# A change to a kernel

A Trainium2 kernel in raw Bass. Each change is traced through the code before it is run; then its result is given, and at the end why.

## The inputs

From the reference program:

~~~python
kernel_name = 'mk_pixart_seq_d4_seqx_r8_9d4382'
~~~

The reference program's inputs, by name, type and shape:

~~~text
x: float32 [16, 56, 128]
cond_1024: float32 [16, 128]
ctx_1024: float32 [16, 1500, 128]
L0_xcond_ln_gamma: float32 [128]
L0_xcond_ln_beta: float32 [128]
L0_xcond_Wq: float32 [128, 128]
L0_xcond_Wk: float32 [128, 128]
L0_xcond_Wv: float32 [128, 128]
L0_xcond_router_W: float32 [384, 3]
L0_xcond_router_b: float32 [3]
L0_xcond_e_w1: float32 [3, 384, 256]
L0_xcond_e_b1: float32 [3, 256]
L0_xcond_e_w2: float32 [3, 256, 128]
L0_xcond_e_b2: float32 [3, 128]
L0_xcond_gate_w1: float32 [384, 128]
L0_xcond_gate_b1: float32 [128]
L0_xcond_gate_w2: float32 [128, 128]
L0_xcond_gate_b2: float32 [128]
L0_xcond_out_w: float32 [128, 128]
L0_xcond_out_b: float32 [128]
L1_xcond_Wq: float32 [128, 128]
L1_xcond_bq: float32 [128]
L1_xcond_Wkv: float32 [128, 256]
L1_xcond_bkv: float32 [256]
L1_xcond_Wp: float32 [128, 128]
L1_xcond_bp: float32 [128]
L1_xcond_Wss_q: float32 [128, 256]
L1_xcond_bss_q: float32 [256]
L1_xcond_Wss_kv: float32 [128, 256]
L1_xcond_bss_kv: float32 [256]
L2_xcond_W_mod: float32 [128, 768]
L2_xcond_b_mod: float32 [768]
L2_xcond_W_qkv: float32 [128, 384]
L2_xcond_b_qkv: float32 [384]
L2_xcond_W_proj: float32 [128, 128]
L2_xcond_b_proj: float32 [128]
L2_xcond_W_qc: float32 [128, 128]
L2_xcond_b_qc: float32 [128]
L2_xcond_W_kvc: float32 [128, 256]
L2_xcond_b_kvc: float32 [256]
L2_xcond_W_cproj: float32 [128, 128]
L2_xcond_b_cproj: float32 [128]
L2_xcond_W_mlp1: float32 [128, 512]
L2_xcond_b_mlp1: float32 [512]
L2_xcond_W_mlp2: float32 [512, 128]
L2_xcond_b_mlp2: float32 [128]
L3_xcond_ln1_g: float32 [128]
L3_xcond_ln1_b: float32 [128]
L3_xcond_aff1_w: float32 [128, 256]
L3_xcond_aff1_b: float32 [256]
L3_xcond_ln2_g: float32 [128]
L3_xcond_ln2_b: float32 [128]
L3_xcond_aff2_w: float32 [128, 256]
L3_xcond_aff2_b: float32 [256]
L3_xcond_sa_qw: float32 [128, 128]
L3_xcond_sa_qb: float32 [128]
L3_xcond_sa_kw: float32 [128, 128]
L3_xcond_sa_kb: float32 [128]
L3_xcond_sa_vw: float32 [128, 128]
L3_xcond_sa_vb: float32 [128]
L3_xcond_sa_ow: float32 [128, 128]
L3_xcond_sa_ob: float32 [128]
L3_xcond_ca_qw: float32 [128, 128]
L3_xcond_ca_qb: float32 [128]
L3_xcond_ca_kw: float32 [128, 128]
L3_xcond_ca_kb: float32 [128]
L3_xcond_ca_vw: float32 [128, 128]
L3_xcond_ca_vb: float32 [128]
L3_xcond_ca_ow: float32 [128, 128]
L3_xcond_ca_ob: float32 [128]
L3_xcond_ffn_w1: float32 [128, 512]
L3_xcond_ffn_b1: float32 [512]
L3_xcond_ffn_w2: float32 [512, 128]
L3_xcond_ffn_b2: float32 [128]
~~~

## The kernel

This version passes the check below. Parts that the changes do not touch are left out, as marked.

~~~python
from contextlib import ExitStack
import concourse.bass as bass
from concourse import mybir
F32 = mybir.dt.float32
F16 = mybir.dt.float16
ALU = mybir.AluOpType
ACT = mybir.ActivationFunctionType
AX = mybir.AxisListType
B, T, D = 16, 56, 128
S = 1500
C = 12
KC = S // C
NT = 3
TC = C // NT
TK = S // NT
NH, DH = 16, 8
HG = 4
NG = NH // HG
GW = HG * T
# ... lines 20 to 24 left out
E = 3
# ... lines 26 to 37 stand in the diff
NORMS = [0, 2, 2, 2, 0, 0, 0, 2, 2, 2, 0, 0]
# ... lines 39 to 44 stand in the diff
    "L0_xcond_router_W",
# ... lines 46 to 67 left out
NM = 14
def build(nc, x, cond, ctx, w, out, layers=4):
    with ExitStack() as stack:
        sems = {}
        def sem(name):
            if name not in sems:
                sems[name] = stack.enter_context(nc.semaphore(name))
            return sems[name]
        def sb(name, shape, dt=F32):
            return stack.enter_context(nc.sbuf_tensor(name, shape, dt))
        PS = stack.enter_context(nc.psum_tensor("PS", [128, 8, 512], F32))
        W = {}
# ... lines 80 to 100 left out
        ident = sb("ident", [128, 128])
# ... lines 102 to 105 left out
        mask = sb("mask", [128, HG])
# ... lines 107 to 113 left out
        mod = sb("mod", [128, NM, B])
        X = sb("X", [128, R])
        A = [sb(f"A{i}", [128, R]) for i in range(10)]
        CEN, SQ, STD, XH = A[0], A[1], A[2], A[3]
        OALL = sb("OALL", [128, R])
        cx = sb("cx", [KC, 2, C, D])
        cxT = sb("cxT", [128, S])
        v_sb = sb("v_sb", [KC, 2, C, D])
# ... lines 122 to 129 left out
        norm_b = sb("norm_b", [KC, 2, 2, C])
        mod_b = sb("mod_b", [128, 2, 2])
        k_hi = sb("k_hi", [128, S], F16)
        k_lo = sb("k_lo", [128, S], F16)
        k_st = sb("k_st", [128, 2, NG, S], F16)
# ... lines 135 to 140 left out
        msplit = sb("msplit", [PW, NP, 3], F16)
# ... lines 142 to 147 stand in the diff
        ql_all = q_parts[:, 2 * R:4 * R].bitcast(F16).rearrange("p (b h t) -> p b h t", b=B, h=HG)
# ... lines 149 to 163 left out
        pT_b = A[8][0:T, :]
# ... lines 165 to 180 stand in the diff
                both((b, 0, b % 2, b), (b + 1, (b + 1) // 4, (b + 1) % 2, (b + 1) % 4))
            with eng.Fori(1, B // 4) as i:
# ... lines 183 to 185 left out
        def pipeline(eng, first, body):
            def at(b, i=None):
                return (b, b // 2, b % 2) if i is None else (2 * i + b, i + b // 2, b % 2)
            first()
            for b in range(2):
                body(*[at(b + k) for k in range(4)])
            with eng.Fori(1, B // 2 - 2) as i:
                for b in range(2):
                    body(*[at(b + k, i) for k in range(4)])
            for b in range(B - 4, B):
                body(*[at(b + k) if b + k < B else None for k in range(4)])
        def ge_ahead(pe, *waits):
            values = [(name, v if isinstance(v, int) else pe.snap(v)) for name, v in waits]
# ... lines 199 to 204 stand in the diff
            return PS[:, 2 * k:2 * k + 2, 0:HR]
        def halves(t):
            return t.rearrange("p (u r) -> p u r", u=2) if isinstance(t, bass.AP) else t[:, :].rearrange("p (u r) -> p u r", u=2)
        def by_batch(t):
            return t[:, :].rearrange("p (b t) -> p b t", b=B)
# ... lines 210 to 212 left out
        def cross_of(layer):
            if layer == 1:
                return dict(n=0, norm=0, mod=True, kw=W["L1_xcond_Wkv"][:, 0, 0:D], vw=W["L1_xcond_Wkv"][:, 0, D:2 * D],
                            kb=col("L1_xcond_bkv", 0), vb=col("L1_xcond_bkv", 1),
                            ow=W["L1_xcond_Wp"][:, 0, :], ob=col("L1_xcond_bp"))
            if layer == 2:
                return dict(n=1, norm=1, mod=False, kw=W["L2_xcond_W_kvc"][:, 0, 0:D],
                            vw=W["L2_xcond_W_kvc"][:, 0, D:2 * D],
                            kb=col("L2_xcond_b_kvc", 0), vb=col("L2_xcond_b_kvc", 1),
                            ow=W["L2_xcond_W_cproj"][:, 0, :], ob=col("L2_xcond_b_cproj"))
            return dict(n=2, norm=None, mod=False, kw=W["L3_xcond_ca_kw"][:, 0, :], vw=W["L3_xcond_ca_vw"][:, 0, :],
                        kb=col("L3_xcond_ca_kb"), vb=col("L3_xcond_ca_vb"),
                        ow=W["L3_xcond_ca_ow"][:, 0, :], ob=col("L3_xcond_ca_ob"))
        CROSS_Q = {
# ... lines 227 to 252 left out
        def _(sp):
# ... lines 254 to 259 left out
            for layer in range(layers):
                n0 = B * (layer - 1)
                def load(batch):
                    b, i, p = batch
                    if layer == 1 and isinstance(b, int) and b < 2:
                        ge(sp, "ev_ready", B - 3 + b)
                        ge(sp, "bn_done", B - 3 + b)
                    else:
                        ge(sp, "cxT_ready", NT * (n0 + b - 1))
                    sp.dma_start(cx[:, p, :, :], ctx[bass.ds(b, 1)].rearrange("o (p c) d -> (o p) c d", p=KC))\
                      .then_inc(sem(f"cx_loaded{p}"), 16)
# ... lines 271 to 275 left out
                if layer == 0:
# ... lines 277 to 287 left out
                    with sp.Fori(1, B // 4) as i:
# ... lines 289 to 294 stand in the diff
                    ge(sp, f"q_mx_loaded{p}", 16 * (B // 2) * (layer - 1))
                for g in range(NG):
                    for c, src in enumerate((qh_all, ql_all, qh_all)):
                        sp.dma_start(q_all[32 * c:32 * c + 32, g, :, :],
                                     src[32 * g:32 * g + 32, :, :, :].rearrange("p b h t -> p b (h t)"))\
                          .then_inc(sem("q_stacked"), 16)
                sp.wait_ge(sem("q_stacked"), 16 * 3 * NG * layer)
# ... lines 302 to 305 left out
                def q_scores(batch):
                    ge(sp, "scores_ready", C * (n0 + batch[0] - 1))
                    q_for(batch, q_st, "q_loaded")
# ... lines 309 to 332 stand in the diff
                        stack(following, 1)
                        q_scores(following)
                    if behind:
                        q_max(behind)
# ... lines 337 to 344 stand in the diff
              .then_inc(sem("stored"), 16)
            sp.wait_ge(sem("stored"), 16)
        @block.gpsimd
        def _(pool):
            pool.memset(ident[:, :], 0.0).then_inc(sem("ident_zero"), 1)
            pool.memset(mean_w[:, :], 1.0 / D).then_inc(sem("consts"), 1)
# ... lines 351 to 373 left out
            def self_copies(layer):
                s = SELF[layer][0]
                def copies(batch):
                    b, i, p = batch
                    ge(pool, "ss_ready", B * s + b - 1)
                    pool.tensor_tensor(qm_b[:, p, :, :], rows_of(A[5], b).unsqueeze(1).to_broadcast([128, NH, T]),
                                       mask16[:, :].unsqueeze(2).to_broadcast([128, NH, T]), ALU.mult)\
                        .then_inc(sem("self_copied"), 1)
                    pool.tensor_copy(xn_b[:, p, :], rows_of(A[4], b)).then_inc(sem("self_copied"), 1)
                    pool.tensor_copy(kk_b[:, p, :], rows_of(A[6], b)).then_inc(sem("self_copied"), 1)
                ge(pool, "self_qkv", s + 1)
                ge(pool, "dve_consts", 2 + HG)
                copies((0, 0, 0))
                copies((1, 0, 1))
# ... lines 388 to 394 stand in the diff
                    b, i, p = batch
                    if cr["norm"] is not None:
                        ge(pool, "cx_normed", n0 + b - 1)
                        pool.tensor_copy(norm_b[:, p, 0, :], mean_all[:, bass.ds(b, 1), :].rearrange("p o c -> p (o c)"))\
                            .then_inc(sem("norm_copied"), 1)
                        pool.tensor_copy(norm_b[:, p, 1, :],
                                         rstd_all[:, cr["norm"], bass.ds(b, 1), :].rearrange("p o c -> p (o c)"))\
                            .then_inc(sem("norm_copied"), 1)
                    if cr["mod"]:
# ... lines 404 to 425 stand in the diff
# ... lines 426 to 438 left out
            act.activation(A[4][:, :], XH[:, :], ACT.Identity, scale=col("L0_xcond_ln_gamma"),
                           bias=col("L0_xcond_ln_beta")).then_inc(sem("nx_done"), 1)
# ... lines 441 to 474 left out
            def l0_last(b):
                copy_probs(b, 0)
# ... lines 477 to 482 stand in the diff
                    ge(act, "rstd_done", 1)
                act.activation(std_all[:, :, :], var_all[:, :, :], ACT.Sqrt, bias=eps[0:KC, k:k + 1])\
# ... lines 485 to 488 left out
            for k in range(2 * E + 1):
                bias = col("L0_xcond_e_b1", k) if k < 2 * E else col("L0_xcond_gate_b1")
# ... lines 491 to 493 left out
# ... lines 494 to 540 stand in the diff
                        if c in SLOT_MISC:
# ... lines 542 to 568 stand in the diff
                    ge(act, "ffn_hid_ready", (layer - 2) * 4 + k + 1)
                    act.activation(halves(A[5 + k]), pair(k), f[4], bias=col(f[1], k)).then_inc(sem("ffn_hid_done"), 1)
# ... lines 571 to 587 left out
        def _(pe):
# ... lines 589 to 685 left out
            def l0_last(b):
# ... lines 687 to 692 stand in the diff
# ... lines 693 to 699 left out
            for k in range(2 * E + 1):
# ... lines 701 to 712 left out
                if k >= 2 and k % 2 == 0:
                    e = k // 2 - 1
# ... lines 715 to 721 stand in the diff
            def cross(layer):
                cr = cross_of(layer)
                n0 = B * cr["n"]
                wq_, _, src, signal = CROSS_Q[layer]
# ... lines 726 to 729 left out
                linear(pair(2), [wq_], [half_of(src)], "cq_ready")
# ... lines 731 to 770 stand in the diff
# ... lines 771 to 787 left out
                def values(batch, c):
# ... lines 789 to 791 left out
                    if c % TC == 0:
                        ge(pe, "v_done", NT * (n0 + b) + c // TC + 1)
# ... lines 794 to 808 stand in the diff
                    ge(pe, "exp_done", n - 1)
# ... lines 810 to 812 left out
                    lo, _ = SC_BANKS[c % 2]
                    for g in range(NG):
                        last = mm(PS[0:KC, lo + g // 2, (g % 2) * GW:(g % 2) * GW + GW], k_st[0:ROWS, p, g, c * KC:(c + 1) * KC],
# ... lines 816 to 825 stand in the diff
                def attend(batch, following, behind, _):
                    u = 0
                    for c in range(C):
# ... lines 829 to 833 left out
                        if c in SLOT_MISC:
                            of_next, k = SLOT_MISC[c]
                            if following if of_next else behind:
                                misc(following if of_next else behind, k)
                        if c:
# ... lines 839 to 857 stand in the diff
                ge(pe, "self_qkv", s + 1)
                def front(batch):
                    b, i, p = batch
                    n = B * s + b
                    ge(pe, "self_copied", 3 * (n + 1))
                    ge(pe, "sv_done", n)
                    mm(PS[0:T, 6, 0:D], xn_b[:, p, :], wts[2], start=True, stop=True).then_inc(sem("sv_ready"), 1)
                    ge(pe, "ss_shifted", n - 1)
                    for rb in range(NP):
                        last = mm(PS[0:PW, 2 * p, rb * T:(rb + 1) * T],
                                  qm_b[:, p, 2 * rb:2 * rb + 2, :].rearrange("p h t -> p (h t)"),
                                  kk_b[:, p, :], start=True, stop=True)
                    last.then_inc(sem("ss_ready"), 1)
# ... lines 871 to 878 left out
                def values(batch):
# ... lines 880 to 882 left out
                    for g in range(NG):
                        mm(PS[32 * g:32 * g + 32, 7, 0:GW], vv_b[:, p, 32 * g:32 * g + 32],
                           pT_b[:, g * GW:(g + 1) * GW], start=True, stop=True, skip_group_check=True)
                    for g in range(NG):
# ... lines 887 to 900 stand in the diff
# ... lines 901 to 927 left out
        def _(dve):
            chain = [0]
            def then(instruction):
                chain[0] += 1
                instruction.then_inc(sem("dve_chain"), 1)
                dve.wait_ge(sem("dve_chain"), chain[0])
# ... lines 934 to 944 left out
            dve.tensor_copy(ident16[:, :], ident[:, :]).then_inc(sem("dve_consts"), 1)
            dve.tensor_reduce(mask16[:, :], ident[:, :].rearrange("p (h d) -> p h d", h=NH), AX.X, ALU.add)\
               .then_inc(sem("dve_consts"), 1)
# ... lines 948 to 951 left out
                   .then_inc(sem("dve_consts"), 1)
# ... lines 953 to 1033 left out
                keep_stats(n)
# ... lines 1035 to 1040 stand in the diff
                dve.reciprocal(rstd_all[:, k, :, :], std_all[:, :, :]).then_inc(sem("rstd_done"), 1)
# ... lines 1042 to 1051 left out
            for e in range(E):
                dve.tensor_tensor(A[e][:, :], A[e][:, :], A[3][:, :], ALU.subtract).then_inc(sem("router_shifted"), 1)
# ... lines 1054 to 1056 left out
            then(dve.reciprocal(A[3][:, :], A[3][:, :]))
# ... lines 1058 to 1063 stand in the diff
                if k >= 2 and k % 2 == 0:
# ... lines 1065 to 1070 stand in the diff
                         if e else
                         dve.tensor_scalar(halves(A[6]), pair(3), 0.5, col("L0_xcond_e_b2", e), ALU.mult, ALU.add))
                    if e == 0:
                        dve.tensor_tensor(A[6][:, :], A[6][:, :], A[0][:, :], ALU.mult).then_inc(sem("expert_done"), 1)
                    else:
                        then(dve.tensor_tensor(A[9][:, :], A[9][:, :], A[e][:, :], ALU.mult))
                        dve.tensor_tensor(A[6][:, :], A[6][:, :], A[9][:, :], ALU.add).then_inc(sem("expert_done"), 1)
# ... lines 1078 to 1083 left out
            dve.scalar_tensor_tensor(out=X[:, :], in0=A[8][:, :], scalar=0.5, in1=X[:, :],
                                     op0=ALU.mult, op1=ALU.add).then_inc(sem("x0"), 1)
            dve.wait_ge(sem("x0"), 1)
            def cross(layer):
                cr = cross_of(layer)
                n0 = B * cr["n"]
                _, qb, _, _ = CROSS_Q[layer]
                ge(dve, "cq_ready", layer)
                dve.tensor_scalar(halves(A[7]), pair(2), qb, QSCALE, ALU.add, ALU.mult).then_inc(sem("cq_done"), 1)
# ... lines 1093 to 1126 stand in the diff
                    ge(dve, "max_ready", UNITS * (n0 + b) + u + 1)
# ... lines 1128 to 1145 left out
                                    PS[96:99, MX_BANK:MX_BANK + 2, 0:HR]).then_inc(sem("shift_done"), 1)
# ... lines 1147 to 1153 stand in the diff
                    dve.wait_ge(sem("attn_read"), n + 1)
# ... lines 1155 to 1157 left out
                    dve.reciprocal(orec[:, :], osum[:, 1, :]).then_inc(sem("orec_done"), 1)
# ... lines 1159 to 1170 stand in the diff
                        unit((0, 0, 0), u)
                    shift((0, 0, 0))
                def attend(batch, following, behind, third):
# ... lines 1174 to 1194 left out
                dve.wait_ge(sem("attn_out"), n0 + B)
                dve.tensor_scalar(A[5][:, :], OALL[:, :], cr["vb"], None, ALU.add).then_inc(sem("attn_all"), 1)
                ge(dve, "co_ready", layer)
                done = {1: "x1", 2: "x2_cross", 3: "x3_cross"}[layer]
                dve.scalar_tensor_tensor(out=halves(X), in0=pair(0), scalar=cr["ob"], in1=halves(X),
                                         op0=ALU.add, op1=ALU.add).then_inc(sem(done), 1)
# ... lines 1201 to 1210 stand in the diff
                    ge(dve, "ss_ready", n + 1)
                    sc = PS[0:PW, 2 * p, 0:HR].rearrange("p (k t) -> p k t", k=NP)
                    dve.tensor_reduce(s_mx[:, :], sc, AX.X, ALU.max)\
                       .then_inc(sem("ss_max"), 1)
                    ge(dve, "spT_ready", n - 1)
                    dve.wait_ge(sem("ss_max"), n + 1)
                    dve.tensor_tensor(s_sh[:, p, :, :], sc, s_mx[:, :].unsqueeze(2).to_broadcast([PW, NP, T]),
                                      ALU.subtract).then_inc(sem("ss_shifted"), 1)
                def back(batch):
# ... lines 1220 to 1228 left out
                    dve.wait_ge(sem("so_sum"), n + 1)
# ... lines 1230 to 1239 stand in the diff
                if layer == 2:
                    then(dve.tensor_scalar(halves(A[7]), pair(0), ob, None, ALU.add))
                    then(dve.tensor_tensor(by_batch(A[7]), by_batch(A[7]), spread(GATE_A), ALU.mult))
                    dve.tensor_tensor(X[:, :], X[:, :], A[7][:, :], ALU.add).then_inc(sem("x2_self"), 1)
# ... lines 1244 to 1291 left out
    for name, value in inputs.items():
# ... lines 1293 to 1299 left out
~~~

## The check

Each version is built for the chip and then run in the instruction-level simulator with its race detector on. The run must end, and the outputs must be finite and agree with the reference within bounds. A version can fail by a data race, a semaphore race, a deadlock, NaN or inf, wrong values, a read of memory that it has not written, or a refusal by the build. The simulator fills memory that was never written with NaN and refuses most reads of bytes that still belong to an earlier tile.

## Change 1, to the kernel above

~~~diff
--- before.py
+++ after.py
@@ -26,12 +26,14 @@
 DFF = 4 * D
 ROWS = 99
 UNITS = NP * NT
-LOOPS = B // 2 - 1
 SC_BANKS = ((0, 2), (2, 4))
 MX_BANK = 4
 PV_BANK = 6
 MISC_BANK = 7
 MISC = [("T", 0), ("T", 1), ("T", 2), ("K", 0), ("K", 1), ("K", 2), ("V", 0), ("V", 1), ("V", 2)]
+AHEAD = [(0, k) for k in range(9)] + [(1, k) for k in range(8)]
+PEELED = 6
+DENSE_BANK, SELF_BANK = 0, 1
 SLOT_MISC = {0: (True, 8), 1: (False, 0), 2: (False, 1), 3: (False, 2), 4: (False, 3), 5: (False, 4),
              6: (False, 5), 7: (False, 6), 10: (False, 7)}
 MAXES = [2, 3, 3, 3, 2, 2, 2, 2, 2, 3, 0, 0]
@@ -39,6 +41,8 @@
 SHIFT_SLOT = 10
 PIECES = ((0, 2 * TK), (2 * TK, S))
 PIECE_OF = (0, 0, 1)
+RUNS = [(0, 2, 4), (3, 5, 7), (6, 8, 10), (9, 10, 12), (11, 11, 12)]
+ADDS = sum(last > first for first, last, _ in RUNS)
 STACKED = 16 * 3 * NG
 WEIGHTS = [
     "L0_xcond_Wq", "L0_xcond_Wk", "L0_xcond_Wv", "L0_xcond_gate_w1", "L0_xcond_gate_w2", "L0_xcond_out_w",
@@ -142,6 +146,7 @@
         sel = sb("sel", [128, 2, HG, T])
         osum = sb("osum", [128, 2, T])
         orec = sb("orec", [128, T])
+        run_sum = [t[0:KC, :] for t in A[8:10]]
         q_parts = sb("q_parts", [128, 4 * R])
         probs = q_parts[0:KC, 0:3 * R].rearrange("p (n r) -> p n r", n=3)
         qh_all = q_parts[:, 0:2 * R].bitcast(F16).rearrange("p (b h t) -> p b h t", b=B, h=HG)
@@ -165,16 +170,18 @@
         def ge(eng, name, value=1):
             if not (isinstance(value, int) and value <= 0):
                 eng.wait_ge(sem(name), value)
-        def batches(eng, first, both, last, peel=False):
+        def batches(eng, first, both, last):
             first((0, 0, 0))
-            if peel:
-                both((0, 0, 0), (1, 0, 1), True)
-                both((1, 0, 1), (2, 1, 0), True)
-            with eng.Fori(1 if peel else 0, LOOPS) as i:
-                both((2 * i, i, 0), (2 * i + 1, i, 1), True)
-                both((2 * i + 1, i, 1), (2 * i + 2, i + 1, 0), True)
-            both((B - 2, B // 2 - 1, 0), (B - 1, B // 2 - 1, 1), False)
+            for b in range(PEELED):
+                both((b, b // 2, b % 2), (b + 1, (b + 1) // 2, (b + 1) % 2), AHEAD[3 * b:3 * b + 3])
+            with eng.Fori(PEELED // 2, B // 2 - 1) as i:
+                both((2 * i, i, 0), (2 * i + 1, i, 1), [])
+                both((2 * i + 1, i, 1), (2 * i + 2, i + 1, 0), [])
+            both((B - 2, B // 2 - 1, 0), (B - 1, B // 2 - 1, 1), [])
             last((B - 1, B // 2 - 1, 1))
+        def ahead(misc, steps, bank):
+            for b, k in steps:
+                misc((b, 0, b), k, bank)
         def l0_batches(first, both, last, eng):
             first((0, 0, 0, 0))
             for b in range(3):
@@ -199,6 +206,18 @@
             pe.wait_ge(sem("ident_done"), 1)
             for name, v in values:
                 ge(pe, name, v)
+        def added(b, k):
+            of = [last - first for first, last, _ in RUNS]
+            return sum(of) * b + sum(of[:k])
+        def ring_waits(b, c):
+            if c < 3:
+                b, c = b - 1, c + C
+            c -= 3
+            k = [i for i, run in enumerate(RUNS) if run[0] <= c <= run[1]][0]
+            first, last, _ = RUNS[k]
+            if first == last:
+                return [("sums_done", b + 1)]
+            return [("run_added", added(b, k) + max(c - first, 1))]
         def rows_of(t, b):
             return t[:, bass.ds(b * T, T)]
         def pair(k):
@@ -289,6 +308,22 @@
                         for r in range(4):
                             load0(4 * i + r, r)
                     continue
+                def stack(batch, piece):
+                    b, i, p = batch
+                    n = n0 + b
+                    lo, hi = PIECES[piece]
+                    ge(sp, "v_ready", NT * n + (1, NT)[piece])
+                    for g in range(NG):
+                        for c, src in enumerate((k_hi, k_hi, k_lo)):
+                            sp.dma_start(k_st[32 * c:32 * c + 32, p, g, lo:hi], src[32 * g:32 * g + 32, lo:hi])\
+                              .then_inc(sem(f"k_stacked{piece}"), 16)
+                load((0, 0, 0))
+                load((1, 0, 1))
+                stack((0, 0, 0), 0)
+                load((2, 1, 0))
+                stack((0, 0, 0), 1)
+                stack((1, 0, 1), 0)
+                load((3, 1, 1))
                 ge(sp, "q_split", layer)
                 for p in range(2):
                     ge(sp, f"q_loaded{p}", 16 * (B // 2) * (layer - 1))
@@ -309,24 +344,10 @@
                 def q_max(batch):
                     ge(sp, "max_ready", UNITS * (n0 + batch[0] - 1))
                     q_for(batch, q_mx, "q_mx_loaded")
-                def stack(batch, piece):
-                    b, i, p = batch
-                    n = n0 + b
-                    lo, hi = PIECES[piece]
-                    ge(sp, "v_ready", NT * n + (1, NT)[piece])
-                    for g in range(NG):
-                        for c, src in enumerate((k_hi, k_hi, k_lo)):
-                            sp.dma_start(k_st[32 * c:32 * c + 32, p, g, lo:hi], src[32 * g:32 * g + 32, lo:hi])\
-                              .then_inc(sem(f"k_stacked{piece}"), 16)
                 def first():
                     q_max((0, 0, 0))
                     q_scores((0, 0, 0))
                     q_max((1, 0, 1))
-                    stack((0, 0, 0), 0)
-                    load((2, 1, 0))
-                    stack((0, 0, 0), 1)
-                    stack((1, 0, 1), 0)
-                    load((3, 1, 1))
                 def attend(batch, following, behind, third):
                     b, i, p = batch
                     if following:
@@ -337,8 +358,6 @@
                         stack(behind, 0)
                         if not (isinstance(b, int) and b + 4 >= B):
                             load((b + 4, i + 2, p))
-                load((0, 0, 0))
-                load((1, 0, 1))
                 pipeline(sp, first, attend)
             sp.wait_ge(sem("rows_out"), 2)
             sp.dma_start(out.rearrange("b t d -> (b t) d").rearrange("(k p) d -> p k d", p=PW), xrows[:, :, :])\
@@ -388,7 +407,7 @@
                 with pool.Fori(1, B // 2) as i:
                     for p in range(2):
                         copies((2 * i + p, i, p))
-            def cross_copies(layer):
+            def cross_copies(layer, rest):
                 cr = cross_of(layer)
                 n0 = B * cr["n"]
                 def copies(batch):
@@ -404,22 +423,44 @@
                         ge(pool, "cxT_done", NT * (b - 1))
                         pool.tensor_copy(mod_b[:, p, :], mod[:, KV_SCALE:KV_SHIFT + 1, bass.ds(b, 1)]
                                          .rearrange("p k o -> p (k o)")).then_inc(sem("mod_copied"), 1)
-                if cr["norm"] is None:
+                if not rest:
+                    if layer == 1:
+                        ge(pool, "rstd_done", 2)
+                    if cr["norm"] is not None:
+                        copies((0, 0, 0))
+                        copies((1, 0, 1))
                     return
-                if layer == 1:
-                    ge(pool, "rstd_done", 2)
-                copies((0, 0, 0))
-                copies((1, 0, 1))
-                with pool.Fori(1, B // 2) as i:
-                    for p in range(2):
-                        copies((2 * i + p, i, p))
+                def attend(batch, following, behind, third):
+                    b, i, p = batch
+                    if behind and cr["norm"] is not None:
+                        copies(behind)
+                    k = 0
+                    for first, last, _ in RUNS:
+                        if first == last:
+                            continue
+                        n = ADDS * (n0 + b) + k
+                        chunks = C * (n0 + b) + first
+                        ge(pool, "exp_done", chunks + 2)
+                        ge(pool, "run_read", n - 1)
+                        acc = run_sum[k % 2]
+                        for c in range(first + 1, last + 1):
+                            if c > first + 1:
+                                ge(pool, "exp_done", chunks + c - first + 1)
+                                ge(pool, "run_added", added(n0 + b, k) + c - first - 1)
+                            pool.tensor_tensor(acc, probs[:, first % 3, :] if c == first + 1 else acc, probs[:, c % 3, :],
+                                               ALU.add).then_inc(sem("run_added"), 1)
+                        k += 1
+                pipeline(pool, lambda: None, attend)
             if layers > 1:
-                cross_copies(1)
+                cross_copies(1, False)
+                cross_copies(1, True)
             if layers > 2:
+                cross_copies(2, False)
                 self_copies(2)
-                cross_copies(2)
+                cross_copies(2, True)
             if layers > 3:
                 self_copies(3)
+                cross_copies(3, True)
         @block.scalar
         def _(act):
             for name in FIRST_WEIGHTS:
@@ -477,6 +518,34 @@
                 copy_probs(b, 1)
                 copy_evidence(b)
             l0_batches(l0_first, l0_both, l0_last, act)
+            def preparation(layer):
+                cr = cross_of(layer)
+                n0 = B * cr["n"]
+                def misc(batch, k, bank=MISC_BANK):
+                    b, i, p = batch
+                    n = n0 + b
+                    kind, t = MISC[k]
+                    if kind == "T":
+                        ge(act, "cxT_ready", NT * n + t + 1)
+                        dst = cxT[:, TK * t:TK * t + TK]
+                        if cr["mod"]:
+                            if t == 0:
+                                ge(act, "mod_copied", b + 1)
+                            act.activation(dst, PS[:, bank, 0:TK], ACT.Identity, scale=mod_b[:, p, 0:1],
+                                           bias=mod_b[:, p, 1:2]).then_inc(sem("cxT_done"), 1)
+                        else:
+                            act.activation(dst, PS[:, bank, 0:TK], ACT.Copy).then_inc(sem("cxT_done"), 1)
+                    elif kind == "K":
+                        ge(act, "k_ready", NT * n + t + 1)
+                        ge(act, f"k_stacked{PIECE_OF[t]}", STACKED * n)
+                        act.activation(k_hi[:, TK * t:TK * t + TK], PS[:, bank, 0:TK], ACT.Identity, bias=cr["kb"])\
+                           .then_inc(sem("k_hi_done"), 1)
+                    else:
+                        ge(act, "v_ready", NT * n + t + 1)
+                        act.activation(v_sb[:, p, TC * t:TC * t + TC, :],
+                                       PS[0:KC, bank, :].rearrange("p (c d) -> p c d", c=TC), ACT.Copy)\
+                           .then_inc(sem("v_done"), 1)
+                return misc
             ge(act, "stats_done", B)
             for k in range(2):
                 if k == 1:
@@ -494,47 +563,29 @@
                 act.activation(halves(A[7]), pair(1 + k % 2), ACT.Identity, bias=bias).then_inc(sem("hid_z"), 1)
                 act.activation(halves(A[8]), pair(1 + k % 2), ACT.Tanh, bias=half[:, k:k + 1], scale=0.5)\
                    .then_inc(sem("hid_tanh"), 1)
+                if layers > 1:
+                    ahead(preparation(1), AHEAD[3 * k:3 * k + 3], DENSE_BANK)
             ge(act, "gate_ready")
             act.activation(halves(A[7]), pair(0), ACT.Tanh, bias=half[:, 7:8], scale=0.25).then_inc(sem("gate_tanh"), 1)
             def cross(layer):
                 cr = cross_of(layer)
                 n0 = B * cr["n"]
+                misc = preparation(layer)
+                ge(act, "cq_done", layer)
+                ge(act, "q_stacked", 16 * 3 * NG * (layer - 1))
+                ge(act, "dve_consts", 2 + HG)
+                for h in range(HG):
+                    act.activation(qh_all[:, :, h, :], by_batch(A[7]), ACT.Copy, scale=mask[:, h:h + 1])\
+                       .then_inc(sem("q_high"), 1)
                 ge(act, "q_stacked", 16 * 3 * NG * layer)
-                def misc(batch, k):
-                    b, i, p = batch
-                    n = n0 + b
-                    kind, t = MISC[k]
-                    if kind == "T":
-                        ge(act, "cxT_ready", NT * n + t + 1)
-                        dst = cxT[:, TK * t:TK * t + TK]
-                        if cr["mod"]:
-                            if t == 0:
-                                ge(act, "mod_copied", b + 1)
-                            act.activation(dst, PS[:, MISC_BANK, 0:TK], ACT.Identity, scale=mod_b[:, p, 0:1],
-                                           bias=mod_b[:, p, 1:2]).then_inc(sem("cxT_done"), 1)
-                        else:
-                            act.activation(dst, PS[:, MISC_BANK, 0:TK], ACT.Copy).then_inc(sem("cxT_done"), 1)
-                    elif kind == "K":
-                        ge(act, "k_ready", NT * n + t + 1)
-                        ge(act, f"k_stacked{PIECE_OF[t]}", STACKED * n)
-                        act.activation(k_hi[:, TK * t:TK * t + TK], PS[:, MISC_BANK, 0:TK], ACT.Identity, bias=cr["kb"])\
-                           .then_inc(sem("k_hi_done"), 1)
-                    else:
-                        ge(act, "v_ready", NT * n + t + 1)
-                        act.activation(v_sb[:, p, TC * t:TC * t + TC, :],
-                                       PS[0:KC, MISC_BANK, :].rearrange("p (c d) -> p c d", c=TC), ACT.Copy)\
-                           .then_inc(sem("v_done"), 1)
-                def first():
-                    for k in range(len(MISC)):
-                        misc((0, 0, 0), k)
-                    for k in range(len(MISC) - 1):
-                        misc((1, 0, 1), k)
                 def attend(batch, following, behind, _):
                     b, i, p = batch
                     for c in range(C):
                         n = C * (n0 + b) + c
                         ge(act, "scores_ready", n + 1)
                         ge(act, "pv_done", n - 2)
+                        for wait, value in ring_waits(n0 + b, c):
+                            ge(act, wait, value)
                         lo, hi = SC_BANKS[c % 2]
                         act.activation(probs[:, c % 3, :].rearrange("p (u r) -> p u r", u=2), PS[0:KC, lo:hi, 0:HR],
                                        ACT.Exp).then_inc(sem("exp_done"), 1)
@@ -542,27 +593,38 @@
                             of_next, k = SLOT_MISC[c]
                             if following if of_next else behind:
                                 misc(following if of_next else behind, k)
-                pipeline(act, first, attend)
+                pipeline(act, lambda: None, attend)
             def self_attention(layer):
                 s = SELF[layer][0]
-                def front(batch):
+                misc = preparation(layer)
+                def own_values(batch):
                     b, i, p = batch
                     n = B * s + b
                     ge(act, "sv_ready", n + 1)
                     ge(act, "spv_ready", n - 1)
                     act.activation(vv_b[:, p, :], PS[0:T, 6, 0:D], ACT.Copy).then_inc(sem("sv_done"), 1)
+                def exponentials(batch):
+                    b, i, p = batch
+                    n = B * s + b
                     ge(act, "ss_shifted", n + 1)
                     act.activation(s_sh[:, p, :, :], s_sh[:, p, :, :], ACT.Exp).then_inc(sem("ss_exp"), 1)
+                def first(n):
+                    own_values(n)
+                    exponentials(n)
                 def back(batch):
                     b, i, p = batch
                     n = B * s + b
                     ge(act, "spT_ready", n + 1)
                     ge(act, "spv_ready", n)
                     act.activation(halves(pT_b), PS[0:T, 4:6, 0:HR], ACT.Copy).then_inc(sem("spT_done"), 1)
-                def both(b, n, more):
+                def both(b, n, beside):
                     back(b)
-                    front(n)
-                batches(act, front, both, back, layer == 2)
+                    ahead(misc, beside[0:1], SELF_BANK)
+                    own_values(n)
+                    ahead(misc, beside[1:2], SELF_BANK)
+                    exponentials(n)
+                    ahead(misc, beside[2:3], SELF_BANK)
+                batches(act, first, both, back)
             def ffn(layer):
                 f = FFN[layer]
                 for k in range(DFF // D):
@@ -687,6 +749,44 @@
                 turn_probs(b, 0)
                 turn_probs(b, 1)
                 l0_evidence(b)
+            def preparation(layer):
+                cr = cross_of(layer)
+                n0 = B * cr["n"]
+                def misc(batch, k, bank=MISC_BANK):
+                    b, i, p = batch
+                    n = n0 + b
+                    kind, t = MISC[k]
+                    if k == 0:
+                        ge(pe, "v_done", NT * n)
+                    else:
+                        was, wt = MISC[k - 1]
+                        if was == "K":
+                            ge(pe, "k_hi_done", NT * n + wt + 1)
+                            ge(pe, "k_lo_done", NT * n + wt + 1)
+                        else:
+                            ge(pe, {"T": "cxT_done", "V": "v_done"}[was], NT * n + wt + 1)
+                    if kind == "T":
+                        if t == 0:
+                            if cr["norm"] is None:
+                                ge(pe, f"cx_loaded{p}", 16 * (B // 2 * cr["n"] + i + 1))
+                            else:
+                                ge(pe, "cx_normed", n + 1)
+                        for c in range(TC):
+                            last = pe.transpose(PS[:, bank, c * KC:(c + 1) * KC], cx[:, p, TC * t + c, :],
+                                                ident[0:KC, 0:KC])
+                        last.then_inc(sem("cxT_ready"), 1)
+                    elif kind == "K":
+                        ge(pe, "cxT_done", NT * n + t + 1)
+                        mm(PS[:, bank, 0:TK], cr["kw"], cxT[:, TK * t:TK * t + TK], start=True, stop=True)\
+                            .then_inc(sem("k_ready"), 1)
+                    else:
+                        ge(pe, "cxT_done", NT * n + t + 1)
+                        for c in range(TC):
+                            k0 = (TC * t + c) * KC
+                            last = mm(PS[0:KC, bank, c * D:(c + 1) * D], cxT[:, k0:k0 + KC], cr["vw"],
+                                      start=True, stop=True)
+                        last.then_inc(sem("v_ready"), 1)
+                return misc
             l0_batches(l0_first, l0_both, l0_last, pe)
             ge(pe, "w_loaded", 16 * (len(WEIGHTS) - len(FIRST_WEIGHTS) + 2 * E))
             ge(pe, "evT_done", B)
@@ -715,7 +815,11 @@
                     ge(pe, "hid_done", k)
                     ge(pe, "expert_done" if e else "router_logits", e if e else 3)
                     linear(pair(3), [w2[:, e, j, :] for j in range(2)], [half_of(OALL), half_of(A[3])], "expert_ready")
+                if layers > 1:
+                    ahead(preparation(1), AHEAD[3 * k:3 * k + 3], DENSE_BANK)
             ge(pe, "hid_done", 2 * E + 1)
+            if layers > 1:
+                ge(pe, "v_done", 2 * NT - 1)
             linear(pair(0), [W["L0_xcond_gate_w2"][:, 0, :]], [half_of(OALL)], "gate_ready")
             ge(pe, "expert_done", E)
             linear(pair(3), [W["L0_xcond_out_w"][:, 0, :]], [half_of(A[6])], "delta_ready")
@@ -731,40 +835,7 @@
                 ge(pe, "cq_done", layer)
                 ge(pe, "dve_consts", 2 + HG)
                 ge(pe, "k_ones")
-                def misc(batch, k):
-                    b, i, p = batch
-                    n = n0 + b
-                    kind, t = MISC[k]
-                    if k == 0:
-                        ge(pe, "v_done", NT * n)
-                    else:
-                        was, wt = MISC[k - 1]
-                        if was == "K":
-                            ge(pe, "k_hi_done", NT * n + wt + 1)
-                            ge(pe, "k_lo_done", NT * n + wt + 1)
-                        else:
-                            ge(pe, {"T": "cxT_done", "V": "v_done"}[was], NT * n + wt + 1)
-                    if kind == "T":
-                        if t == 0:
-                            if cr["norm"] is None:
-                                ge(pe, f"cx_loaded{p}", 16 * (B // 2 * (layer - 1) + i + 1))
-                            else:
-                                ge(pe, "cx_normed", n + 1)
-                        for c in range(TC):
-                            last = pe.transpose(PS[:, MISC_BANK, c * KC:(c + 1) * KC], cx[:, p, TC * t + c, :],
-                                                ident[0:KC, 0:KC])
-                        last.then_inc(sem("cxT_ready"), 1)
-                    elif kind == "K":
-                        ge(pe, "cxT_done", NT * n + t + 1)
-                        mm(PS[:, MISC_BANK, 0:TK], cr["kw"], cxT[:, TK * t:TK * t + TK], start=True, stop=True)\
-                            .then_inc(sem("k_ready"), 1)
-                    else:
-                        ge(pe, "cxT_done", NT * n + t + 1)
-                        for c in range(TC):
-                            k0 = (TC * t + c) * KC
-                            last = mm(PS[0:KC, MISC_BANK, c * D:(c + 1) * D], cxT[:, k0:k0 + KC], cr["vw"],
-                                      start=True, stop=True)
-                        last.then_inc(sem("v_ready"), 1)
+                misc = preparation(layer)
                 def unit(batch, u):
                     b, i, p = batch
                     n = n0 + b
@@ -794,15 +865,20 @@
                     if c == 0:
                         ge(pe, "attn_read", n0 + b)
                     for g in range(NG):
-                        mm(PS[32 * g:32 * g + 32, PV_BANK, 0:GW], v_sb[:, p, c, 32 * g:32 * g + 32],
+                        last = mm(PS[32 * g:32 * g + 32, PV_BANK, 0:GW], v_sb[:, p, c, 32 * g:32 * g + 32],
                            probs[:, c % 3, g * GW:(g + 1) * GW], start=(c == 0), stop=(c == C - 1),
                            skip_group_check=True)
-                def sums(batch, c):
+                    last.then_inc(sem("pv_done"), 1)
+                def sums(batch, k):
+                    b, i, p = batch
+                    first, c, _ = RUNS[k]
+                    if first < c:
+                        ge(pe, "run_added", added(n0 + b, k + 1))
                     for g in range(NG):
                         last = mm(PS[32 * g:32 * g + 32, PV_BANK, GW:2 * GW], ones32[0:KC, :],
-                                  probs[:, c % 3, g * GW:(g + 1) * GW], start=False, stop=(c == C - 1),
-                                  skip_group_check=True)
-                    last.then_inc(sem("pv_done"), 1)
+                                  (run_sum[k % 2] if first < c else probs[:, c % 3, :])[:, g * GW:(g + 1) * GW],
+                                  start=False, stop=(c == C - 1), skip_group_check=True)
+                    last.then_inc(sem("run_read" if first < c else "sums_done"), 1)
                 def scores(batch, c):
                     b, i, p = batch
                     n = C * (n0 + b) + c
@@ -816,10 +892,6 @@
                                   q_st[0:ROWS, p, g, :], start=True, stop=True)
                     last.then_inc(sem("scores_ready"), 1)
                 def first():
-                    for k in range(len(MISC)):
-                        misc((0, 0, 0), k)
-                    for k in range(len(MISC) - 1):
-                        misc((1, 0, 1), k)
                     for u in range(UNITS):
                         unit((0, 0, 0), u)
                     shift((0, 0, 0))
@@ -839,19 +911,23 @@
                             values(batch, c - 1)
                         if tiles:
                             unit(following, tiles.pop(0))
-                        if c:
-                            sums(batch, c - 1)
+                        for k, run in enumerate(RUNS):
+                            if run[2] == c:
+                                sums(batch, k)
                         for t in tiles:
                             unit(following, t)
                         if following and c == SHIFT_SLOT:
                             shift(following)
                     values(batch, C - 1)
-                    sums(batch, C - 1)
+                    for k, run in enumerate(RUNS):
+                        if run[2] == C:
+                            sums(batch, k)
                 pipeline(pe, first, attend)
                 ge(pe, "attn_all", layer)
                 linear(pair(0), [cr["ow"]], [half_of(A[5])], "co_ready")
             def self_attention(layer):
                 s, wts, _, ow, _ = SELF[layer]
+                misc = preparation(layer)
                 ge(pe, f"L{layer}_xn")
                 for k in range(2):
                     linear(pair(2 + k), [wts[k]], [half_of(A[4])], "self_lin")
@@ -887,14 +963,17 @@
                         last = mm(PS[32 * g:32 * g + 32, 7, GW:2 * GW], ones32[0:T, :],
                                   pT_b[:, g * GW:(g + 1) * GW], start=True, stop=True, skip_group_check=True)
                     last.then_inc(sem("spv_ready"), 1)
-                def both(b, n, more):
+                def both(b, n, beside):
                     turn(b)
+                    ahead(misc, beside[0:1], SELF_BANK)
                     front(n)
+                    ahead(misc, beside[1:2], SELF_BANK)
                     values(b)
+                    ahead(misc, beside[2:3], SELF_BANK)
                 def back(b):
                     turn(b)
                     values(b)
-                batches(pe, front, both, back, layer == 2)
+                batches(pe, front, both, back)
                 ge(pe, f"so_all{layer}")
                 linear(pair(0), [ow], [half_of(A[5])], "so_ready")
             def ffn(layer):
@@ -1035,6 +1114,32 @@
             def l0_last(b):
                 l0_recip(b)
                 l0_evidence(b)
+            def preparation(layer):
+                cr = cross_of(layer)
+                n0 = B * cr["n"]
+                def normalise(batch, chunks=range(C)):
+                    b, i, p = batch
+                    if chunks[0] == 0:
+                        ge(dve, f"cx_loaded{p}", 16 * (B // 2 * (layer - 1) + i + 1))
+                        ge(dve, "norm_copied", 2 * (n0 + b + 1))
+                    for c in chunks:
+                        last = dve.tensor_scalar(cx[:, p, c, :], cx[:, p, c, :], norm_b[:, p, 0, c:c + 1],
+                                                 norm_b[:, p, 1, c:c + 1], ALU.subtract, ALU.mult)
+                    if chunks[-1] == C - 1:
+                        last.then_inc(sem("cx_normed"), 1)
+                def k_low(batch, k, bank=MISC_BANK):
+                    kind, t = MISC[k]
+                    if kind != "K":
+                        return
+                    b, i, p = batch
+                    n = n0 + b
+                    ge(dve, "k_hi_done", NT * n + t + 1)
+                    ge(dve, f"k_stacked{PIECE_OF[t]}", STACKED * n)
+                    cols = slice(TK * t, TK * t + TK)
+                    dve.scalar_tensor_tensor(out=k_lo[:, cols], in0=PS[:, bank, 0:TK], scalar=cr["kb"],
+                                             in1=k_hi[:, cols], op0=ALU.add, op1=ALU.subtract)\
+                       .then_inc(sem("k_lo_done"), 1)
+                return normalise, k_low
             l0_batches(l0_first, l0_both, l0_last, dve)
             for k in range(2):
                 ge(dve, "std_done", k + 1)
@@ -1058,6 +1163,10 @@
             for e in range(E):
                 last = dve.tensor_tensor(A[e][:, :], A[e][:, :], A[3][:, :], ALU.mult)
             then(last)
+            if layers > 1:
+                normalise, k_low = preparation(1)
+                normalise((0, 0, 0))
+                normalise((1, 0, 1))
             for k in range(2 * E + 1):
                 ge(dve, "hid_tanh", k + 1)
                 ge(dve, "hid_z", k + 1)
@@ -1065,6 +1174,8 @@
                     ge(dve, "expert_ready", k // 2)
                 dve.scalar_tensor_tensor(out=(OALL, A[3])[k % 2][:, :], in0=A[8][:, :], scalar=1.0, in1=A[7][:, :],
                                          op0=ALU.add, op1=ALU.mult).then_inc(sem("hid_done"), 1)
+                if layers > 1:
+                    ahead(k_low, AHEAD[3 * k:3 * k + 3], DENSE_BANK)
                 if k >= 2 and k % 2 == 0:
                     e = k // 2 - 1
                     then(dve.tensor_scalar(halves(A[9]), pair(3), 0.5, col("L0_xcond_e_b2", e), ALU.mult, ALU.add)
@@ -1093,34 +1204,11 @@
                 dve.wait_ge(sem("cq_done"), layer)
                 ge(dve, "q_stacked", 16 * 3 * NG * (layer - 1))
                 for h in range(HG):
-                    last = dve.tensor_scalar(qh_all[:, :, h, :], by_batch(A[7]), mask[:, h:h + 1], None, ALU.mult)
-                then(last)
-                for h in range(HG):
+                    ge(dve, "q_high", HG * (layer - 1) + h + 1)
                     last = dve.scalar_tensor_tensor(out=ql_all[:, :, h, :], in0=by_batch(A[7]), scalar=mask[:, h:h + 1],
                                                     in1=qh_all[:, :, h, :], op0=ALU.mult, op1=ALU.subtract)
                 last.then_inc(sem("q_split"), 1)
-                def normalise(batch, chunks=range(C)):
-                    b, i, p = batch
-                    if chunks[0] == 0:
-                        ge(dve, f"cx_loaded{p}", 16 * (B // 2 * (layer - 1) + i + 1))
-                        ge(dve, "norm_copied", 2 * (n0 + b + 1))
-                    for c in chunks:
-                        last = dve.tensor_scalar(cx[:, p, c, :], cx[:, p, c, :], norm_b[:, p, 0, c:c + 1],
-                                                 norm_b[:, p, 1, c:c + 1], ALU.subtract, ALU.mult)
-                    if chunks[-1] == C - 1:
-                        last.then_inc(sem("cx_normed"), 1)
-                def k_low(batch, k):
-                    kind, t = MISC[k]
-                    if kind != "K":
-                        return
-                    b, i, p = batch
-                    n = n0 + b
-                    ge(dve, "k_hi_done", NT * n + t + 1)
-                    ge(dve, f"k_stacked{PIECE_OF[t]}", STACKED * n)
-                    cols = slice(TK * t, TK * t + TK)
-                    dve.scalar_tensor_tensor(out=k_lo[:, cols], in0=PS[:, MISC_BANK, 0:TK], scalar=cr["kb"],
-                                             in1=k_hi[:, cols], op0=ALU.add, op1=ALU.subtract)\
-                       .then_inc(sem("k_lo_done"), 1)
+                normalise, k_low = preparation(layer)
                 def unit(batch, u):
                     b, i, p = batch
                     t, rb = u // NP, u % NP
@@ -1147,7 +1235,7 @@
                 def finish(batch):
                     b, i, p = batch
                     n = n0 + b
-                    ge(dve, "pv_done", C * (n + 1))
+                    ge(dve, "sums_done", n + 1)
                     dve.tensor_tensor(sel[:, :, :, :].rearrange("p a h t -> p (a h t)"), PS[:, PV_BANK, 0:2 * GW],
                                       sel_mask[:, :, :, :].rearrange("p a h t -> p (a h t)"), ALU.mult)\
                        .then_inc(sem("attn_read"), 1)
@@ -1159,12 +1247,6 @@
                     dve.wait_ge(sem("orec_done"), n + 1)
                     dve.tensor_tensor(rows_of(OALL, b), osum[:, 0, :], orec[:, :], ALU.mult).then_inc(sem("attn_out"), 1)
                 def first():
-                    if cr["norm"] is not None:
-                        normalise((0, 0, 0))
-                        normalise((1, 0, 1))
-                    for b in range(2):
-                        for k in range(len(MISC)):
-                            k_low((b, 0, b), k)
                     if cr["norm"] is not None:
                         normalise((2, 1, 0))
                     for u in range(UNITS):
@@ -1201,10 +1283,14 @@
                 dve.wait_ge(sem(done), 1)
             def self_attention(layer):
                 s, _, bs, _, ob = SELF[layer]
+                normalise, k_low = preparation(layer)
                 ge(dve, "self_lin", 2 * s + 1)
                 then(dve.tensor_scalar(halves(A[5]), pair(2), bs[0], QSCALE, ALU.add, ALU.mult))
                 ge(dve, "self_lin", 2 * s + 2)
                 dve.tensor_scalar(halves(A[6]), pair(3), bs[1], None, ALU.add).then_inc(sem("self_qkv"), 1)
+                if layer == 2:
+                    normalise((0, 0, 0))
+                    normalise((1, 0, 1))
                 def front(batch):
                     b, i, p = batch
                     n = B * s + b
@@ -1230,10 +1316,13 @@
                     dve.reciprocal(orec[:, :], osum[:, 1, :]).then_inc(sem("so_rec"), 1)
                     dve.wait_ge(sem("so_rec"), n + 1)
                     dve.tensor_tensor(rows_of(OALL, b), osum[:, 0, :], orec[:, :], ALU.mult).then_inc(sem("so_out"), 1)
-                def both(b, n, more):
+                def both(b, n, beside):
+                    ahead(k_low, beside[0:1], SELF_BANK)
                     front(n)
+                    ahead(k_low, beside[1:2], SELF_BANK)
                     back(b)
-                batches(dve, front, both, back, layer == 2)
+                    ahead(k_low, beside[2:3], SELF_BANK)
+                batches(dve, front, both, back)
                 dve.wait_ge(sem("so_out"), B * (s + 1))
                 dve.tensor_scalar(A[5][:, :], OALL[:, :], bs[2], None, ALU.add).then_inc(sem(f"so_all{layer}"), 1)
                 ge(dve, "so_ready", s + 1)
~~~

### Trace

1. The diff, hunk by hunk.
 - Constants: `AHEAD` holds 17 steps, `PEELED = 6`, `DENSE_BANK, SELF_BANK = 0, 1`. `RUNS` gives `ADDS = 4`.
 - `run_sum` names rows 0:KC of A[8] and A[9].
 - `batches` peels six trips and passes slices of `AHEAD`. `ahead`, `added` and `ring_waits` are new.
 - SP: `stack` and the first four loads move ahead of the `q_split` wait.
 - Pool: `cross_copies` is split by `rest`. Copies of batches 0 and 1 come early; the remainder move into a `pipeline` body that also adds `probs` into `run_sum` (semaphores `run_added`, `run_read`).
 - ACT: `preparation` misc steps run beside the experts and self attention. `q_high` is made by ACT. `exp_done` gains ring waits.
 - PE: the same `preparation`. `pv_done` moves to `values`; `sums` reads `run_sum` or `probs` and signals `run_read` or `sums_done`.
 - DVE: `normalise` and `k_low` move into `preparation`. `first` keeps only `normalise((2, 1, 0))`. `finish` waits on `sums_done`.

2. Run arithmetic. `of = [2, 2, 2, 1, 0]`, so `sum(of) = 7`, and `added(0, 1) = 2`. Pool emits two adds for run 0, so PE's `sums(batch, 0)` at slot 4 waits `run_added >= 2`. Runs 1, 2 and 3 end at 4, 6 and 7. The counts agree. `acc = run_sum[k % 2]` with four adds-runs per batch keeps its parity across batches, and `run_read >= n - 1` means that run n-2, the last user of that buffer, was read. This closes.

3. Probs ring. Is a slot overwritten before Pool reads it? Chunk 3 replaces chunk 0: it waits `run_added >= 1`, and the first add reads chunks 0 and 1. Chunk 5 replaces chunk 2 and waits for 2. For batch 1, chunk 0 replaces chunk 9 of batch 0 and waits `added(0, 3) + 1 = 7`, the final add. Chunk 2 replaces chunk 11 and waits `sums_done >= 1`. `pv_done >= n - 2` covers the `values` reads. For batch 0 all values are at most zero and are skipped. Closes.

4. PSUM. `values` with `start=(c == 0)` runs at slot 1, before the first `sums` at slot 4. The Trainium skill's PSUM page says that `first_mm` clears the bits of the bank in that quadrant; the later `start=False` write at columns GW to 2*GW therefore overwrites first and then accumulates. `sums_done` comes last on PE, and that engine's matmuls complete in order, so `finish` reads finished sums. Bank 1 is unused by self attention's score banks 2*p (0 and 2), its 4:6, 6 and 7. Expert hidden pairs 1 and 2 are banks 2 to 5 and expert output is banks 6 and 7, so bank 0 is free; the gate's `pair(0)` waits `v_done >= 5`, and steps up to batch 1's V1 make exactly 3 + 2 = 5. Closes.

5. Preparation beside the experts. Does it cycle? At k=1 PE's K1 step needs `k_lo_done` of K0; DVE makes that after `hid_done` 2, which needs ACT's tanh of k=1, issued before ACT's own `ahead`. At step 12 (k=4, batch 1 K0) ACT needs `k_stacked0 >= STACKED`; SP's `stack((0, 0, 0), 0)` needs only `v_ready >= 1`, from k=2. The transposes need `cx_normed`, and DVE normalises batches 0 and 1 before the expert loop, with `norm_copied` 2 and 4 from `cross_copies(1, False)`. Closes.

6. Norm copies in the cross pipeline. The roles first: `pipeline` calls `body(*[at(b + k) for k in range(4)])`, so for batch 0 `following` is 1, `behind` is 2 and `third` is 3. `norm_copied` stands at 4 after the early copies. Pool's `attend(0)` begins with `copies(behind)`, batch 2, raising it to 6. DVE's `first` runs `normalise((2, 1, 0))`, waiting `2 * (0 + 2 + 1) = 6`. That is met.

7. Who normalises batch 3, and when? The body of DVE's `attend` is left out, but the printed lines narrow it. PE's `SLOT_MISC[1] = (False, 0)` runs misc step 0 of `behind` at slot 1, and that step waits `cx_normed >= n + 1`. In PE's `attend(1)`, `behind` is batch 3, so `cx_normed >= 4` is needed by slot 1. The normalises before the expert loop and in `first` have covered batches 0 to 2 only. `NORMS = [0, 2, 2, 2, 0, 0, 0, 2, 2, 2, 0, 0]` spreads twelve chunks over slots 1 to 9, and DVE's `attend` names `third`. Batch 3 therefore has to be normalised in DVE's `attend(0)`, starting at slot 1; doing it as `behind` in `attend(1)` would itself be too late for slot 1.

8. What does that normalise wait for? With chunk 0 of batch 3: `ge(dve, "norm_copied", 2 * (n0 + b + 1))` is 8. The count stands at 6. The increments 7 and 8 come from `copies(behind)` with `behind` = 3, which is at the head of Pool's `attend(1)`. Pool's stream reaches it only after the whole of `attend(0)`, since a wait in that stream holds what follows. The last run there waits `exp_done >= 9 + 2 = 11`, so chunks 0 to 10 of batch 0 must be through ACT.

9. Can ACT reach chunk 10 while DVE is held at slot 1? ACT needs `scores_ready >= 11`, so PE must pass to slot 9 or 10 of `attend(0)`. On its way PE runs `unit(following, ...)` from `tiles`. `MAXES` sums to 24, `UNITS` = NP*NT = 8*3 = 24, with 23 of them in slots 0 to 8 if the table is taken at its slots. Their results land at `MX_BANK = 4`, and DVE reads each after `max_ready`. PE's wait lines inside `unit` are left out; two banks (4 and 5, before `PV_BANK` 6) cannot hold two dozen unread units, so that wait has to exist for PSUM reuse. DVE, held in order behind `norm_copied >= 8`, reads none of the later ones.

10. A second link is visible. PE's misc for `behind` goes through K0, K1 and K2, and the step after a K waits `k_lo_done`; those steps sit at slots 4 to 6, with K1 at slot 5 waiting for K0's `k_lo_done`. DVE makes `k_lo` for batch 2 inside the same `attend(0)`, after slot 1. So PE stops by slot 5 at the latest even without the unit wait, and scores cannot reach chunk 10.

11. The circle: DVE slot 1 waits for Pool's copies of batch 3; Pool waits for exp chunk 10 of batch 0; ACT waits for PE's scores; PE waits at slot 5 or earlier for DVE. Does any other line supply `norm_copied`? `cross_copies(1, False)` copies batches 0 and 1 only, and `cross_copies(2, False)` follows later in Pool's stream. The removed loop `with pool.Fori(1, B // 2)` waited only for `cx_normed >= n0 + b - 1` and, for layer 1, `cxT_done`, with no dependence on exponentials; with it batch 3 was copied in time. Nothing closes the suspicion.

12. Remaining places. The `q_high` counts HG per layer agree with DVE's `HG * (layer - 1) + h + 1`. `sums_done >= n + 1` is one per batch. A[8] and A[9] as `run_sum` are written only after exponentials of cross attention; layer 1's queue order around that is partly left out. No earlier fault appears.

13. Weighing: the cycle in steps 7 to 11 occurs in the first batch of layer 1 on any schedule, since every link is a wait or in-order stream. An unseen part of it is DVE's `attend` body, strongly fixed by `NORMS`, `third` and PE's slot 1 wait. The forecast is a stop in the first cross attention.

Verdict before the run: it deadlocks (chance of passing: 7 in 100).

### Result

The version deadlocked.

~~~text
DeadlockException: Deadlock detected!
simulate(): machine quiescent with 28 timeline(s) still parked — deadlock:
  core 0 I-1287: parked on SemWait { wait: SyncWait { sync_type: semaphore, id: 139, ant_name: Some("exp_done"), wait_mode: sem_ge_imm, wait_value: Some(5), wait_reg: None }, receive_overhead_ns: 35 }
  core 0 I-13977: parked on SemWait { wait: SyncWait { sync_type: semaphore, id: 135, ant_name: Some("norm_copied"), wait_mode: sem_ge_imm, wait_value: Some(8), wait_reg: None }, receive_overhead_ns: 7 }
  core 0 I-240: parked on SemWait { wait: SyncWait { sync_type: semaphore, id: 112, ant_name: Some("v_ready"), wait_mode: sem_ge_imm, wait_value: Some(7), wait_reg: None }, receive_overhead_ns: 0 }
[cut]
~~~

## Trying a fix

Steps 7 to 11 found this circle. The parked `norm_copied` 8 is step 8's wait for batch 3; Pool stops even earlier than step 8 says, at `exp_done` 5, run 1 of batch 0. Pool must copy `third`, and batch 2 before the pipeline.

~~~diff
--- before.py
+++ after.py
@@ -431,8 +431,10 @@
                         copies((1, 0, 1))
                     return
+                if cr["norm"] is not None:
+                    copies((2, 1, 0))
                 def attend(batch, following, behind, third):
                     b, i, p = batch
-                    if behind and cr["norm"] is not None:
-                        copies(behind)
+                    if third and cr["norm"] is not None:
+                        copies(third)
                     k = 0
                     for first, last, _ in RUNS:
~~~

Batch 3's copies now precede the additions of batch 0. Copying batch b+3 waits for `cx_normed` n0+b+2 and, in layer 1, `cxT_done` 3(b+2), both supplied by work before `attend(b)`. Batches 0 to 15 are still copied once each, so the counts agree in layers 1 and 2. The remaining risk is a second fault in the unseen waits, or a race around `run_sum`, that the early stop hid. Chance of passing: 83 in 100.

The patched version passed the check.

The run confirms that copying `third`, with batch 2 copied before the pipeline, cures the cycle; the patched version was not run on a chip. All of the change stays, the additions on Pool included. The price is that the adds of `attend(b)` now stand behind copies guarded by `cx_normed` n0+b+2, one more than with `behind`. The head of `attend` is not the only place: batch 3's copies could probably also follow run 0's adds, since the parked `exp_done` 5 places Pool past them while DVE was held; that order was not run.

## Why change 1 failed

The rule comes from the code: waits placed in in-order streams form a cycle when each stream's supply stands behind its own wait. Before the change, Pool's copies loop had no wait on exponentials, so it ran ahead of the consumer. A chip would hang too; the Trainium skill's page on debugging hangs names unsatisfiable semaphore waits as a cause.

The trace in hindsight. Steps 6 to 8 decided it, by setting the copies made against the count that DVE asks for.

Step 3 is false in "For batch 0 all values are at most zero", if it speaks of the ring waits of the whole batch: that holds for chunks 0 to 2 only; chunk 3 waits `run_added` >= 1 and chunk 11 waits 6.

Step 9 is false in "23 of them in slots 0 to 8": 2+3+3+3+2+2+2+2+2 = 21.

Steps 7, 9 and 10 rested on left-out DVE and PE lines. The message and the passing run bear out that DVE asks for batch 3 during batch 0. Pool stopped at its second run rather than at the last run that step 8 traced, so the early PE link of step 9 is likelier than the K link of step 10.

To carry over. When an engine's free-running copies are moved into a per-batch loop beside work that waits on later stages, compare how many batches ahead the consumer asks for the copies with how many batches ahead the new loop makes them.
